# A change to a kernel

A Trainium2 kernel in Tile for eight cores. Each change is traced through the code before it is run; then its result is given, and at the end why.

## The inputs

From the reference program:

~~~python
kernel_name = 'mk_cond_resid_d1_seqx_r4_689616'
~~~

The reference program's inputs, by name, type and shape, before any split over the cores:

~~~text
x: bfloat16 [2, 1024, 256]
cond_1024: bfloat16 [2, 256]
L0_cond_w_q: bfloat16 [256, 256]
L0_cond_b_q: bfloat16 [256]
L0_cond_w_k: bfloat16 [256, 256]
L0_cond_b_k: bfloat16 [256]
L0_cond_w_v: bfloat16 [256, 256]
L0_cond_b_v: bfloat16 [256]
L0_cond_w_o: bfloat16 [256, 256]
L0_cond_b_o: bfloat16 [256]
L0_cond_w_f1: bfloat16 [256, 1024]
L0_cond_b_f1: bfloat16 [1024]
L0_cond_w_f2: bfloat16 [1024, 256]
L0_cond_b_f2: bfloat16 [256]
L0_cond_w_ada: bfloat16 [256, 1536]
L0_cond_b_ada: bfloat16 [1536]
~~~

## The kernel

This version passes the check below. Lines that stand in the diff are not repeated here, as marked.

~~~python
import math
import numpy as np
import concourse.bass as bass
import concourse.mybir as mybir
from concourse.libnrt import (
    TRN2_NUM_CORES_PER_NODE,
    PhysicalAddress,
    get_dma_mask_from_physical,
    logical_to_physical_core_id,
)
from concourse.kernels.custom_comms.operand import DstId, remote_transfer
AF = mybir.ActivationFunctionType
OP = mybir.AluOpType
AX = mybir.AxisListType
BF = mybir.dt.bfloat16
F32 = mybir.dt.float32
NODE = TRN2_NUM_CORES_PER_NODE
D, H, HD, FF = 256, 16, 16, 1024
P = 128
EPS = 1e-7
MAXT = float(np.float32(1.0 - 1e-5))
A = float(np.arctanh(np.float64(MAXT)))
LNA2 = 2.0 * math.log(A)
def _beta(a, b):
    return math.exp(math.lgamma(a) + math.lgamma(b) - math.lgamma(a + b))
C = _beta(HD / 2, 0.5) / _beta(D / 2, 0.5)
LNC = math.log(C)
TINY = 1e-18
# ... lines 29 to 34 stand in the diff
        "cond_1024": ("core_a", None),
    }
def _engines(ps, pd, taken, n):
    free = get_dma_mask_from_physical(ps, pd) & ~taken
    mine = [e for e in range(16) if free >> e & 1][:n]
    assert len(mine) == n
    return sum(1 << e for e in mine)
def kernel(tc, ins, outs):
    nc = tc.nc
    V, S, G, T = nc.vector, nc.scalar, nc.gpsimd, nc.tensor
    x_d = ins["x"]
    cond_d = ins["cond_1024"]
    w = lambda n: ins["L0_cond_" + n]
    out_d = outs[0]
    from contextlib import ExitStack
    ctx = ExitStack()
    with ctx:
        cp = ctx.enter_context(tc.tile_pool(name="const", bufs=1))
        wp = ctx.enter_context(tc.tile_pool(name="work", bufs=2))
        pp = ctx.enter_context(tc.tile_pool(name="probs", bufs=3))
# ... lines 55 to 69 stand in the diff
        bkqv = cp.tile([1, 3 * D], BF, name="bkqv")
# ... lines 71 to 77 stand in the diff
        nc.sync.dma_start(out=comb[:, :, 0:D], in_=w("w_f2").rearrange("(k p) n -> p k n", p=P))
        nc.sync.dma_start(out=wada[:, :, 512:1536], in_=wada_v[:, :, 512:1536])
        wo2 = cp.tile([P, 2, 512], BF, name="wo2")
        nc.sync.dma_start(out=wo2[:, :, 0:D], in_=w("w_o").rearrange("(k p) n -> p k n", p=P))
        bf1_r = cp.tile([1, FF], BF, name="bf1_r")
        nc.sync.dma_start(out=bf1_r[:], in_=w("b_f1").rearrange("(o n) -> o n", o=1))
        bo2 = cp.tile([P, 2, D], BF, name="bo2")
        nc.sync.dma_start(out=bo2[:, 0], in_=w("b_o").rearrange("(o n) -> o n", o=1).broadcast_to([P, D]))
        bf2 = cp.tile([P, 2, D], BF, name="bf2")
        nc.sync.dma_start(out=bf2[:, 0], in_=w("b_f2").rearrange("(o n) -> o n", o=1).broadcast_to([P, D]))
# ... lines 88 to 98 stand in the diff
                        pattern=[[HD, 8], [0, P]], channel_multiplier=-1)
        e4 = cp.tile([1, 4], BF, name="e4")
        V.memset(e4[:, 0:2], 0.0)
# ... lines 102 to 109 stand in the diff
        v_loc = kv[:, KW:KVW].rearrange("p (c h e) -> p c h e", c=2, h=H)
        V.memset(v_loc[:, :, :, HD:VW], 1.0)
        def kT(c):
            if c < 2:
                return kT_loc[:, :, c * P : (c + 1) * P]
            d, cc = (c - 2) // 2, c % 2
            return recv[:, d, 0:KW].rearrange("p (h n) -> p h n", h=2)[:, :, cc * P : (cc + 1) * P]
        def vv(c):
            if c < 2:
                return v_loc[:, c]
            d, cc = (c - 2) // 2, c % 2
            return recv[:, d, KW:KVW].rearrange("p (c h e) -> p c h e", c=2, h=H)[:, cc]
        def small(name, shape):
            return wp.tile([P] + shape, F32, name=name)
        def act(out, in_, func, scale=1.0, bias=0.0, **kw):
            return S.activation(out, in_, func, bias=bias, scale=scale, **kw)
        tt, ts, stt = V.tensor_tensor, V.tensor_scalar, V.scalar_tensor_tensor
        def dot(in0, in1, accum, name, scale=1.0):
            j = wp.tile([P, D], F32, name=name)
            V.tensor_tensor_reduce(out=j[:], in0=in0, in1=in1, scale=scale, scalar=0.0, op0=OP.mult, op1=OP.add, accum_out=accum)
        def norm2(in_, accum, name, eng):
            if eng is S:
                j = wp.tile([P, D], F32, name=name)
                act(j[:], in_, AF.Square, accum_out=accum)
            else:
                dot(in_, in_, accum, name)
# ... lines 136 to 213 stand in the diff
                for k in range(2):
# ... lines 215 to 292 stand in the diff
                    o = cp.tile([P, n, P], BF, name=name)
                    G.tensor_copy(o[:], src.unsqueeze(2).broadcast_to([P, n, P]))
                    return o
                condB = spread(condT[:], 2, "condB")
                def adaB(c0, name, bias=0.0):
                    pb = ps_m.tile([P, D], F32, name="pm")
                    for k in range(2):
                        T.matmul(pb[:], lhsT=condB[:, k, :], rhs=wada[:, k, c0 : c0 + D], start=(k == 0), stop=False)
                    T.matmul(pb[:], lhsT=ones[0:1, :], rhs=bada_r[0:1, c0 : c0 + D], start=False, stop=True)
                    o = cp.tile([P, D], BF, name=name)
# ... lines 303 to 310 stand in the diff
                pc = ps_m.tile([P, 16], F32, name="pm")
                for h in range(2):
                    cs = slice(768 + h * P, 768 + (h + 1) * P)
                    for k in range(2):
                        T.matmul(pc[:, h : h + 1], lhsT=wada[:, k, cs], rhs=condT[:, k : k + 1], start=(k == 0), stop=False, skip_group_check=True)
                    T.matmul(pc[:, h : h + 1], lhsT=bada_r[0:1, cs], rhs=ones[0:1, 0:1], start=False, stop=True, skip_group_check=True)
                for c in range(8):
                    T.matmul(pc[:, 2 + c : 3 + c], lhsT=bf1_r[0:1, c * P : (c + 1) * P], rhs=ones[0:1, 0:1], start=True, stop=True, skip_group_check=True)
# ... lines 319 to 324 stand in the diff
                    pw = ps_m.tile([P, 4, 2, P], BF, name="pm")
# ... lines 326 to 348 stand in the diff
                        T.matmul(pv[:, h, 0:1], lhsT=W[:, k, D + h * P : D + (h + 1) * P], rhs=cols[:, k : k + 1], start=(k == 0), stop=(k == 1), skip_group_check=True)
                    for c in range(8):
                        T.matmul(pv[:, h, 1:2], lhsT=comb[:, c, D + h * P : D + (h + 1) * P], rhs=cols[:, 2 + c : 3 + c], start=(c == 0), stop=(c == 7), skip_group_check=True)
                Wx = wk["Wx"] = cp.tile([P, 2, 3], BF, name="Wx")
                ts(Wx[:, :, 0], shc, 2.0, None, op0=OP.mult)
                ts(Wx[:, :, 1:3], pv[:], 2.0, None, op0=OP.mult)
                kr = cp.tile([P, 2, 3], F32, name="kr")
                tt(out=kr[:], in0=Wx[:], in1=shc.unsqueeze(2).broadcast_to([P, 2, 3]), op=OP.mult)
                krb = cp.tile([P, 4], BF, name="krb")
                krf = cp.tile([P, 4], F32, name="krf")
                tt(out=krf[:, 0:3], in0=kr[:, 0, :], in1=kr[:, 1, :], op=OP.add)
# ... lines 360 to 365 stand in the diff
                ts(kc[:, 0:2], pk[:, 0:2], 0.5, None, op0=OP.mult)
# ... lines 367 to 374 stand in the diff
                ts(c(5), c(5), 1.0, None, op0=OP.add)
                V.reciprocal(c(6), c(5))
                ts(c(7), c(6), 2.0, -1.0, op0=OP.mult, op1=OP.add)
                tt(out=c(8), in0=c(7), in1=c(4), op=OP.mult)
                tt(out=c(9), in0=c(7), in1=c(7), op=OP.mult)
                ts(c(10), c(8), xu2, 1.0, op0=OP.mult, op1=OP.add)
                stt(out=c(11), in0=c(9), scalar=x2_, in1=c(10), op0=OP.mult, op1=OP.add)
                tt(out=c(12), in0=c(10), in1=c(9), op=OP.add)
                tt(out=c(13), in0=c(8), in1=omx2, op=OP.mult)
# ... lines 384 to 390 stand in the diff
                last = t == 1
                Q = S if last else V
                X = xt[:, t, :]
                def psum(shape, dt=F32):
                    if last:
                        return ps_s.tile(shape, dt, name="s")
                    return ps_m.tile(shape, dt, name="pm")
                Ov = O[t][:].rearrange("p (h e) -> p h e", h=H)
                lz = small("lz", [H])
                act(lz[:], Ov[:, :, HD], AF.Ln)
                sqo = wp.tile([P, H, HD], F32, name="sqo")
# ... lines 402 to 418 stand in the diff
                for h in range(2):
                    T.transpose(po[:, h, :], ov[:, h * P : (h + 1) * P], ident[:])
                oT = wp.tile([P, 2, P], BF, name="oT")
                V.tensor_copy(oT[:], po[:])
                pw = psum([P, 512])
                for k in range(2):
                    T.matmul(pw[:], lhsT=oT[:, k, :], rhs=wo2[:, k, :], start=(k == 0), stop=(k == 1))
                ss = small("ssa", [3])
                u = wp.tile([P, D], F32, name="u")
                stt(out=u[:], in0=pw[:, D:512], scalar=so[:, 1:2], in1=bo2[:, 1], op0=OP.mult, op1=OP.add)
                yo = wp.tile([P, D], F32, name="yo")
                stt(out=yo[:], in0=pw[:, 0:D], scalar=so[:, 1:2], in1=bo2[:, 0], op0=OP.mult, op1=OP.add)
                norm2(u[:], ss[:, 1:2], "j1", Q)
# ... lines 432 to 438 stand in the diff
                else:
                    ts(num[:], X, al, None, op0=OP.mult)
                stt(out=num[:], in0=u[:], scalar=be, in1=num[:], op0=OP.mult, op1=OP.add)
                g = small("lnb", [24])
# ... lines 443 to 451 stand in the diff
                tt(out=c(4), in0=c(4), in1=c(5), op=OP.subtract)
                V.reciprocal(c(5), c(4))
                tt(out=c(6), in0=c(2), in1=c(5), op=OP.mult)
                ts(c(7), c(0), -1.0, 1.0, op0=OP.mult, op1=OP.add)
                st2 = small("bn2", [6])
                mv2 = small("mv2", [2])
                V.bn_stats(out=st2[:], in_=num[:])
                V.bn_aggr(out=mv2[:], in_=st2[:])
                xs = wp.tile([P, D], BF, name="xs")
# ... lines 461 to 466 stand in the diff
                for h in range(2):
                    T.transpose(pm2[:, h, :], xs[:, h * P : (h + 1) * P], ident[:])
                xsT = wp.tile([P, 2, P], BF, name="xsT")
                V.tensor_copy(xsT[:], pm2[:])
                pf = psum([P, 512])
                for k in range(2):
                    T.matmul(pf[:], lhsT=xsT[:, k, :], rhs=wk["W"][:, k, :], start=(k == 0), stop=(k == 1))
                px = ps_m.tile([P, 3], F32, name="pm")
                for k in range(2):
                    T.matmul(px[:], lhsT=xsT[:, k, :], rhs=wk["Wx"][:, k, :], start=(k == 0), stop=(k == 1))
                q2 = small("q2", [4])
                norm2(xs[:], q2[:, 0:1], "j1", Q)
                dot(pf[:, D:512], xs[:], q2[:, 1:2], "j2")
# ... lines 480 to 495 stand in the diff
                tt(out=gz[:], in0=zz[:], in1=wk["gmB"][:], op=OP.mult)
                ss = small("ssb", [4])
                u2 = wp.tile([P, D], F32, name="u2")
                stt(out=u2[:], in0=gz[:], scalar=c(18), in1=bf2[:, 1], op0=OP.mult, op1=OP.add)
                f2 = wp.tile([P, D], F32, name="f2")
                stt(out=f2[:], in0=zz[:], scalar=c(18), in1=bf2[:, 0], op0=OP.mult, op1=OP.add)
                norm2(u2[:], ss[:, 1:2], "j1", Q)
                norm2(f2[:], ss[:, 0:1], "j2", Q)
# ... lines 504 to 510 stand in the diff
                    act(nn[:], num[:], AF.Identity, scale=al2)
                else:
                    ts(nn[:], num[:], al2, None, op0=OP.mult)
                stt(out=nn[:], in0=u2[:], scalar=be2, in1=nn[:], op0=OP.mult, op1=OP.add)
                stt(out=gath[:, 0, t, :], in0=nn[:], scalar=rec2, in1=X, op0=OP.mult, op1=OP.add)
            def send(t):
                for arm in tc.SwitchCoreId([mybir.EngineType.Pool], n=2 * NODE):
                    rank = arm.logical % 8
                    ps = arm.pa.phys
                    pd = logical_to_physical_core_id(arm.logical - rank, arm.node_id_4, trn_type="TRN2")
                    if rank:
                        pa_ = PhysicalAddress.from_phys(pd)
                        cc.remote_dma_fused([remote_transfer(dst_ids=[DstId(rid=pa_.rid, pnc=pa_.pnc)],
                                                             dma_engine_mask=_engines(ps, pd, 0, 8),
                                                             remote_sem=sem_y[t].sem, src=gath[:, 0, t], dst=gath[:, rank, t])])
                    else:
# ... lines 527 to 536 stand in the diff
~~~

## The check

Each version is built for the chip and then run in the instruction-level simulator with its race detector on. The run must end, and the outputs must be finite and agree with the reference within bounds. A version can fail by a data race, a semaphore race, a deadlock, NaN or inf, wrong values, a read of memory that it has not written, or a refusal by the build. The simulator fills memory that was never written with NaN and refuses most reads of bytes that still belong to an earlier tile. Tile gives a tile its slot at its first write; tiles of one tag take their slots in the order in which the code first writes them, while other ready work may be reordered; a deadlock over slots is found when the kernel is built. The race detector takes semaphore waits and drains, with what follows from them, as order. Queue order serves between TensorE's matmuls and transposes, except in the row-tile case below; on another engine it does not order a compute instruction's write after an earlier compute instruction's read, whatever the distance. It also counts as data races, when nothing orders them, two engines on one PSUM bank and 32-partition quadrant, reads included; two matmuls from different row tiles of one tiling mode into one bank and quadrant; and two Pool instructions in which different Q7 cores both read or both write the same 16 partitions, the cores being counted from each operand's start partition. A wait on an engine's compute instruction covers its earlier compute instructions. Most reads of SBUF or PSUM bytes last written under another tensor's name are refused, padding included.

## Change 1, to the kernel above

~~~diff
--- before.py
+++ after.py
@@ -29,6 +29,7 @@
 VW = HD + 1
 KW = 2 * 256
 KVW = KW + 2 * H * VW
+WARM = 36
 def input_shard_spec():
     return {
         "x": ("core_a", ("core_b", "hbm"), None),
@@ -55,15 +56,15 @@
         ps_s = ctx.enter_context(tc.tile_pool(name="ps_s", bufs=2, space=bass.MemoryType.PSUM))
         ps_o = ctx.enter_context(tc.tile_pool(name="ps_o", bufs=1, space=bass.MemoryType.PSUM))
         ps_m = ctx.enter_context(tc.tile_pool(name="ps_m", bufs=2, space=bass.MemoryType.PSUM))
-        S.preload_act_table_set("natural_log_exp_and_others")
         xt = cp.tile([P, 2, D], BF, name="xt")
         xv = x_d[0].rearrange("(t p) d -> p t d", p=P)
         nc.sync.dma_start(out=xt[:], in_=xv)
-        condT = cp.tile([P, 2], BF, name="condT")
-        S.dma_start(out=condT[:], in_=cond_d.rearrange("o (k p) -> p (o k)", p=P))
         wada = cp.tile([P, 2, 6 * D], BF, name="wada")
         wada_v = w("w_ada").rearrange("(k p) n -> p k n", p=P)
         S.dma_start(out=wada[:, :, 0:512], in_=wada_v[:, :, 0:512])
+        condT = cp.tile([P, 2], BF, name="condT")
+        S.dma_start(out=condT[:], in_=cond_d.rearrange("o (k p) -> p (o k)", p=P))
+        S.preload_act_table_set("natural_log_exp_and_others")
         bada_r = cp.tile([1, 6 * D], BF, name="bada_r")
         nc.sync.dma_start(out=bada_r[:], in_=w("b_ada").rearrange("(o n) -> o n", o=1))
         wkqv = cp.tile([P, 2, 3 * D], BF, name="wkqv")
@@ -71,7 +72,7 @@
         for i, n in enumerate("kqv"):
             nc.sync.dma_start(out=wkqv[:, :, i * D : (i + 1) * D], in_=w("w_" + n).rearrange("(k p) n -> p k n", p=P))
         for i, n in enumerate("kqv"):
-            S.dma_start(out=bkqv[:, i * D : (i + 1) * D], in_=w("b_" + n).rearrange("(o n) -> o n", o=1))
+            nc.sync.dma_start(out=bkqv[:, i * D : (i + 1) * D], in_=w("b_" + n).rearrange("(o n) -> o n", o=1))
         wf1 = cp.tile([P, 2, FF], BF, name="wf1")
         nc.sync.dma_start(out=wf1[:], in_=w("w_f1").rearrange("(k p) n -> p k n", p=P))
         comb = cp.tile([P, 8, 512], BF, name="comb")
@@ -88,11 +89,13 @@
         ones = cp.tile([P, P], BF, name="ones")
         V.memset(ones[:], 1.0)
         ident = cp.tile([P, P], BF, name="ident")
-        G.memset(ident[:], 1.0)
+        hmask = cp.tile([P, 8, P], BF, name="hmask")
+        V.memset(ident[:], 1.0)
+        V.memset(hmask[:], 1.0)
         G.affine_select(out=ident[:], in_=ident[:], compare_op=OP.is_equal, fill=0.0, base=0,
                         pattern=[[-1, P]], channel_multiplier=1)
-        hmask = cp.tile([P, 8, P], BF, name="hmask")
-        V.memset(hmask[:], 1.0)
+        gath = cp.tile([P, 8, 2, D], BF, name="gath")
+        V.memset(gath[:], 0.0)
         G.affine_select(out=hmask[:], in_=hmask[:], compare_op=OP.is_ge, fill=0.0, base=0,
                         pattern=[[-HD, 8], [0, P]], channel_multiplier=1)
         G.affine_select(out=hmask[:], in_=hmask[:], compare_op=OP.is_ge, fill=0.0, base=HD - 1,
@@ -102,8 +105,6 @@
         V.memset(e4[:, 2:4], 1.0)
         sh4 = cp.tile([P, 2, 4], BF, name="sh4")
         V.memset(sh4[:], 0.0)
-        gath = cp.tile([P, 8, 2, D], BF, name="gath")
-        G.memset(gath[:], 0.0)
         recv = cp.tile([P, 3, KVW], BF, name="recv")
         kv = cp.tile([P, KVW], BF, name="kv")
         kT_loc = kv[:, 0:KW].rearrange("p (h n) -> p h n", h=2)
@@ -136,78 +137,58 @@
         with tc.collective(replica_groups=[list(range(8))], shared_outs=[recv[:], gath[:]], sems=3) as cc:
             sem_kv, sem_y0, sem_y1 = cc.sems
             sem_y = [sem_y0, sem_y1]
-            pa = ps_m.tile([P, 4], F32, name="pm")
-            for j in range(4):
-                for k in range(2):
-                    T.matmul(pa[:, j : j + 1], lhsT=wada[:, k, j * P : (j + 1) * P], rhs=condT[:, k : k + 1], start=(k == 0), stop=False, skip_group_check=True)
-                T.matmul(pa[:, j : j + 1], lhsT=bada_r[0:1, j * P : (j + 1) * P], rhs=ones[0:1, 0:1], start=False, stop=True, skip_group_check=True)
-            sc1 = cp.tile([P, 2], F32, name="sc1")
+            manual = tc.manual_schedule(engines={mybir.EngineType.PE, mybir.EngineType.Activation, mybir.EngineType.DVE, mybir.EngineType.Pool})
+            manual.__enter__()
+            warm = ps_m.tile([P, P], F32, name="pm")
+            for i in range(WARM):
+                T.matmul(warm[:], lhsT=ones[:], rhs=ones[:], start=True, stop=True)
             bn = cp.tile([P, 2, 6], F32, name="bn1")
             mv = cp.tile([P, 2, 2], F32, name="mv1")
             x2 = cp.tile([P, 2], F32, name="x2")
             xc = cp.tile([P, 2, D], BF, name="xc")
-            for t in range(2):
-                V.bn_stats(out=bn[:, t, :], in_=xt[:, t, :])
-                V.bn_aggr(out=mv[:, t, :], in_=bn[:, t, :])
-                ts(xc[:, t, :], xt[:, t, :], mv[:, t, 0:1], None, op0=OP.subtract)
-                norm2(xt[:, t, :], x2[:, t : t + 1], "jx", S)
-            ts(sc1[:], pa[:, 2:4], 1.0, None, op0=OP.add)
-            V.tensor_copy(sh4[:, :, 0:2], pa[:, 0:2].unsqueeze(2).broadcast_to([P, 2, 2]))
-            sh2c = cp.tile([P, 2], BF, name="sh2c")
-            ts(sh2c[:], sh4[:, :, 0], 2.0, None, op0=OP.mult)
-            shsq = cp.tile([P, 2], BF, name="shsq")
-            tt(out=shsq[:], in0=sh4[:, :, 0], in1=sh4[:, :, 0], op=OP.mult)
-            xcT = cp.tile([P, 2, 2 * P], BF, name="xcT")
-            sqT = cp.tile([P, 2, 2 * P], BF, name="sqT")
-            py = [ps_s.tile([P, 1024], F32, name="s") for t in range(2)]
-            for t in range(2):
-                pT = ps_m.tile([P, 2, P], BF, name="pm")
-                for h in range(2):
-                    T.transpose(pT[:, h, :], xc[:, t, h * P : (h + 1) * P], ident[:])
-                tp = slice(t * P, (t + 1) * P)
-                ts(xcT[:, 0, tp], pT[:, 0, :], sc1[:, 0:1], None, op0=OP.mult)
-                act(xcT[:, 1, tp], pT[:, 1, :], AF.Identity, scale=sc1[:, 1:2])
-                tt(out=sqT[:, :, tp], in0=xcT[:, :, tp], in1=xcT[:, :, tp], op=OP.mult)
-            pn = ps_m.tile([P, 2, 2], F32, name="pm")
-            for t in range(2):
-                tp = slice(t * P, (t + 1) * P)
-                for h in range(2):
-                    T.matmul(pn[:, 0, t : t + 1], lhsT=xcT[:, h, tp], rhs=sh2c[:, h : h + 1], start=(h == 0), stop=(h == 1))
-                for h in range(2):
-                    T.matmul(pn[:, 1, t : t + 1], lhsT=sqT[:, h, tp], rhs=ones[:, 0:1], start=(h == 0), stop=(h == 1))
-            ps0 = ps_m.tile([P, 1], F32, name="pm")
-            for h in range(2):
-                T.matmul(ps0[:], lhsT=ones[:], rhs=shsq[:, h : h + 1], start=(h == 0), stop=(h == 1))
-            s12 = cp.tile([P, 2, 2], F32, name="s12")
-            V.tensor_copy(s12[:], pn[:])
-            s0 = cp.tile([P, 1], F32, name="s0")
-            V.tensor_copy(s0[:], ps0[:])
             sm = small("lna", [12, 2])
             lnx, n1, d, L1, L2, e, vr, lnv, m1, lnM, w_, l2 = (sm[:, i, :] for i in range(12))
             rw = cp.tile([P, 2, 2], F32, name="rw")
             v_, si = rw[:, :, 0], rw[:, :, 1]
+            for t in range(2):
+                norm2(xt[:, t, :], x2[:, t : t + 1], "jx", S)
+                V.bn_stats(out=bn[:, t, :], in_=xt[:, t, :])
+            for t in range(2):
+                V.bn_aggr(out=mv[:, t, :], in_=bn[:, t, :])
+                ts(xc[:, t, :], xt[:, t, :], mv[:, t, 0:1], None, op0=OP.subtract)
             act(lnx, x2[:], AF.Ln, bias=TINY)
             act(n1, lnx, AF.Exp, scale=0.5)
             ts(d, n1, EPS, MAXT, op0=OP.max, op1=OP.min)
             act(L1, d, AF.Ln, scale=1.0, bias=1.0)
             act(L2, d, AF.Ln, scale=-1.0, bias=1.0)
+            pT = ps_m.tile([P, 2, 2 * P], BF, name="pm")
+            for t in range(2):
+                for h in range(2):
+                    T.transpose(pT[:, h, t * P : (t + 1) * P], xc[:, t, h * P : (h + 1) * P], ident[:])
+            pa = ps_m.tile([P, 4], F32, name="pm")
+            for j in (2, 3, 0, 1):
+                for k in range(2):
+                    T.matmul(pa[:, j : j + 1], lhsT=wada[:, k, j * P : (j + 1) * P], rhs=condT[:, k : k + 1], start=(k == 0), stop=False, skip_group_check=True)
+                T.matmul(pa[:, j : j + 1], lhsT=bada_r[0:1, j * P : (j + 1) * P], rhs=ones[0:1, 0:1], start=False, stop=True, skip_group_check=True)
+            sc1 = cp.tile([P, 2], F32, name="sc1")
+            sh2c = cp.tile([P, 2], BF, name="sh2c")
+            shsq = cp.tile([P, 2], BF, name="shsq")
+            xcT = cp.tile([P, 2, 2 * P], BF, name="xcT")
+            sqT = cp.tile([P, 2, 2 * P], BF, name="sqT")
             tt(out=L1, in0=L1, in1=L2, op=OP.subtract)
             V.reciprocal(L2, L1)
+            ts(sc1[:], pa[:, 2:4], 1.0, None, op0=OP.add)
             stt(out=e, in0=n1, scalar=EPS, in1=L2, op0=OP.max, op1=OP.mult)
+            V.tensor_copy(sh4[:, :, 0:2], pa[:, 0:2].unsqueeze(2).broadcast_to([P, 2, 2]))
             stt(out=vr, in0=e, scalar=4e-6, in1=e, op0=OP.mult, op1=OP.mult)
+            ts(xcT[:, 0, :], pT[:, 0, :], sc1[:, 0:1], None, op0=OP.mult)
+            act(xcT[:, 1, :], pT[:, 1, :], AF.Identity, scale=sc1[:, 1:2])
             tt(out=vr, in0=vr, in1=mv[:, :, 1], op=OP.add)
             act(lnv, vr, AF.Ln)
             act(v_, lnv, AF.Exp, scale=0.5)
-            stt(out=m1, in0=v_, scalar=s0[:], in1=s12[:, 0], op0=OP.mult, op1=OP.add)
-            tt(out=m1, in0=m1, in1=v_, op=OP.mult)
-            tt(out=m1, in0=m1, in1=s12[:, 1], op=OP.add)
-            act(lnM, m1, AF.Ln, bias=TINY)
-            stt(out=l2, in0=lnM, scalar=-LNA2, in1=lnv, op0=OP.add, op1=OP.max)
-            act(si, l2, AF.Exp, scale=0.5)
-            ts(l2, l2, -2.0 * LNC, None, op0=OP.add)
-            hl = cp.tile([P, 2, 2, 2], BF, name="hl")
-            V.tensor_copy(hl[:, :, :, 0], rw[:])
-            tt(out=hl[:, :, :, 1], in0=rw[:], in1=hl[:, :, :, 0], op=OP.subtract)
+            tt(out=shsq[:], in0=sh4[:, :, 0], in1=sh4[:, :, 0], op=OP.mult)
+            ts(sh2c[:], sh4[:, :, 0], 2.0, None, op0=OP.mult)
+            tt(out=sqT[:], in0=xcT[:], in1=xcT[:], op=OP.mult)
             rows4 = cp.tile([4, 3 * D], BF, name="rows4")
             for a, b in ((0, 512), (512, 768)):
                 pr4 = ps_m.tile([4, b - a], F32, name="pm")
@@ -215,78 +196,154 @@
                     T.matmul(pr4[:], lhsT=sh4[:, k, :], rhs=wkqv[:, k, a:b], start=(k == 0), stop=False)
                 T.matmul(pr4[:], lhsT=e4[:], rhs=bkqv[:, a:b], start=False, stop=True)
                 S.copy(rows4[:, a:b], pr4[:])
+            pn = ps_m.tile([P, 5], F32, name="pm")
+            for h in range(2):
+                T.matmul(pn[:, 4:5], lhsT=ones[:], rhs=shsq[:, h : h + 1], start=(h == 0), stop=(h == 1))
             for t in range(2):
-                for a, b in ((0, 512), (512, 768)):
-                    for k in range(2):
-                        T.matmul(py[t][:, a:b], lhsT=xcT[:, k, t * P : (t + 1) * P], rhs=wkqv[:, k, a:b], start=(k == 0), stop=False)
+                for h in range(2):
+                    T.matmul(pn[:, t : t + 1], lhsT=xcT[:, h, t * P : (t + 1) * P], rhs=sh2c[:, h : h + 1], start=(h == 0), stop=(h == 1))
+            pKQ = [ps_o.tile([P, 512], F32, name=f"O{t}") for t in range(2)]
+            pV = ps_s.tile([P, 2, D], F32, name="s")
+            pys = [(pKQ[0][:], 0, 0, 512), (pV[:, 0], 0, 512, 768), (pKQ[1][:], 1, 0, 512), (pV[:, 1], 1, 512, 768)]
+            for h in range(2):
+                T.matmul(pn[:, 2:3], lhsT=sqT[:, h, 0:P], rhs=ones[:, 0:1], start=(h == 0), stop=(h == 1))
+            for h in range(2):
+                T.matmul(pn[:, 3:4], lhsT=sqT[:, h, P : 2 * P], rhs=ones[:, 0:1], start=(h == 0), stop=(h == 1))
+            for i, (o, t, a, b) in enumerate(pys):
+                for k in range(2):
+                    T.matmul(o, lhsT=xcT[:, k, t * P : (t + 1) * P], rhs=wkqv[:, k, a:b], start=(k == 0 and i != 3), stop=False, skip_group_check=True)
+            s12 = cp.tile([P, 5], F32, name="s12")
+            V.tensor_copy(s12[:], pn[:])
+            stt(out=m1, in0=v_, scalar=s12[:, 4:5], in1=s12[:, 0:2], op0=OP.mult, op1=OP.add)
+            tt(out=m1, in0=m1, in1=v_, op=OP.mult)
+            tt(out=m1, in0=m1, in1=s12[:, 2:4], op=OP.add)
+            act(lnM, m1, AF.Ln, bias=TINY)
+            stt(out=l2, in0=lnM, scalar=-LNA2, in1=lnv, op0=OP.add, op1=OP.max)
+            act(si, l2, AF.Exp, scale=0.5)
+            hl = cp.tile([P, 2, 2, 2], BF, name="hl")
+            V.tensor_copy(hl[:, :, :, 0], rw[:])
+            tt(out=hl[:, :, :, 1], in0=rw[:], in1=hl[:, :, :, 0], op=OP.subtract)
             prT = ps_m.tile([4, 2, P], BF, name="pm")
             for t in range(2):
                 T.transpose(prT[:, t, :], hl[:, t].rearrange("p a b -> p (a b)"), ident[:])
             rowsT = cp.tile([4, 2, P], BF, name="rowsT")
             V.tensor_copy(rowsT[:], prT[:])
+            ts(l2, l2, -2.0 * LNC, None, op0=OP.add)
+            for o, t, a, b in pys:
+                T.matmul(o, lhsT=rowsT[:, t, :], rhs=rows4[:, a:b], start=False, stop=True, skip_group_check=True)
+            qm = [cp.tile([P, 2, 8, P], BF, name=f"qm{t}") for t in range(2)]
+            qT = [cp.tile([P, 2, P], BF, name=f"qT{t}") for t in range(2)]
+            src = {(t, n): (pKQ[t][:] if n == 2 else pV[:, t]) for t in range(2) for n in (1, 2)}
+            hsv, fac = {}, {}
             for t in range(2):
-                for a, b in ((0, 512), (512, 768)):
-                    T.matmul(py[t][:, a:b], lhsT=rowsT[:, t, :], rhs=rows4[:, a:b], start=False, stop=True)
-            qm = [cp.tile([P, 2, 8, P], BF, name=f"qm{t}") for t in range(2)]
-            def head_scale(t, a, n):
-                sq = wp.tile([P, n * D], BF, name=f"sqy{n}")
-                act(sq[:], py[t][:, a * D : (a + n) * D], AF.Square)
-                hs = small(f"hs{n}", [n, H])
+                for n in (1, 2):
+                    hsv[t, n] = (cp.tile([P, n * D], BF, name=f"sq{t}{n}"), cp.tile([P, n, H], F32, name=f"hs{t}{n}"),
+                                 cp.tile([P, n], F32, name=f"tot{t}{n}"), cp.tile([P, n, H], F32, name=f"f{t}{n}"))
+            def h_sq(t, n):
+                act(hsv[t, n][0][:], src[t, n], AF.Square)
+            def h_red(t, n):
+                sq, hs, tot, f = hsv[t, n]
                 V.tensor_reduce(out=hs[:].rearrange("p a h -> p (a h)"), in_=sq[:].rearrange("p (g e) -> p g e", e=HD), axis=AX.X, op=OP.add)
-                tot = small(f"tot{n}", [n])
                 V.tensor_reduce(out=tot[:], in_=hs[:], axis=AX.X, op=OP.add)
+            def h_ln(t, n):
+                sq, hs, tot, f = hsv[t, n]
                 act(hs[:], hs[:], AF.Ln, scale=1.0 / (A * A), bias=TINY)
                 act(tot[:], tot[:], AF.Ln, scale=1.0 / (A * A * C * C), bias=TINY)
+            def h_max(t, n):
+                sq, hs, tot, f = hsv[t, n]
                 stt(out=hs[:], in0=hs[:], scalar=l2[:, t : t + 1], in1=tot[:].unsqueeze(2).broadcast_to([P, n, H]), op0=OP.max, op1=OP.max)
-                f = small(f"f{n}", [n, H])
+            def h_exp(t, n):
+                sq, hs, tot, f = hsv[t, n]
                 act(f[:], hs[:], AF.Exp, scale=-0.5)
-                return f
-            def scaled(out, t, a, f):
-                tt(out=out, in0=py[t][:, a * D : (a + 1) * D].rearrange("p (h e) -> p h e", h=H), in1=f.unsqueeze(2).broadcast_to([P, H, HD]), op=OP.mult)
-            for t in range(2):
-                f = head_scale(t, 0, 2)
-                kq = wp.tile([P, 2, H, HD], BF, name="kq")
-                pq = ps_m.tile([P, 2, 2, P], BF, name="pm")
-                for a in range(2):
-                    scaled(kq[:, a], t, a, f[:, a, :])
-                    for h in range(2):
-                        T.transpose(pq[:, a, h, :], kq[:, a].rearrange("p h e -> p (h e)")[:, h * P : (h + 1) * P], ident[:])
-                S.copy(kT_loc[:, :, t * P : (t + 1) * P], pq[:, 0])
-                qT = wp.tile([P, 2, P], BF, name="qT")
-                V.tensor_copy(qT[:], pq[:, 1])
+            def h_mul(out, t, n, a):
+                tt(out=out, in0=src[t, n][:, a * D : (a + 1) * D].rearrange("p (h e) -> p h e", h=H),
+                   in1=hsv[t, n][3][:, a, :].unsqueeze(2).broadcast_to([P, H, HD]), op=OP.mult)
+            kq = [cp.tile([P, 2, H, HD], BF, name=f"kq{t}") for t in range(2)]
+            def h_tr(t, a):
+                pq = ps_m.tile([P, 2, P], BF, name="pm")
+                for h in range(2):
+                    T.transpose(pq[:, h, :], kq[t][:, a].rearrange("p h e -> p (h e)")[:, h * P : (h + 1) * P], ident[:])
+                return pq
+            def mask(eng, t, hg):
+                half, h0 = hg // 2, (hg % 2) * 4
+                eng.tensor_tensor(out=qm[t][:, half, h0 : h0 + 4], in0=qT[t][:, half].unsqueeze(1).broadcast_to([P, 4, P]), in1=hmask[:, h0 : h0 + 4], op=OP.mult)
+            h_sq(0, 2)
+            h_red(0, 2)
+            h_sq(0, 1)
+            h_sq(1, 2)
+            h_ln(0, 2)
+            h_red(0, 1)
+            h_max(0, 2)
+            h_exp(0, 2)
+            h_sq(1, 1)
+            h_mul(kq[0][:, 0], 0, 2, 0)
+            h_mul(kq[0][:, 1], 0, 2, 1)
+            pk = h_tr(0, 0)
+            pq = h_tr(0, 1)
+            h_red(1, 2)
+            h_ln(0, 1)
+            S.copy(kT_loc[:, :, 0:P], pk[:])
+            S.copy(qT[0][:], pq[:])
+            h_ln(1, 2)
+            mask(V, 0, 0)
+            h_max(0, 1)
+            h_exp(0, 1)
+            h_max(1, 2)
+            h_exp(1, 2)
+            mask(V, 0, 1)
+            mask(G, 0, 2)
+            mask(G, 0, 3)
+            h_mul(v_loc[:, 0, :, 0:HD], 0, 1, 0)
+            O = [None, None]
+            def scores(t, kp, hg):
+                half, h0 = hg // 2, (hg % 2) * 4
+                sp = ps_s.tile([P, 2, 512], F32, name="s")
+                for c in range(2):
+                    T.matmul(sp[:, c, :], lhsT=kT(2 * kp + c)[:, half, :], rhs=qm[t][:, half, h0 : h0 + 4, :].rearrange("p h q -> p (h q)"), start=True, stop=True)
+                return sp
+            def probs(sp):
+                pt = pp.tile([P, 2, 4, P], BF, name="pt")
+                act(pt[:].rearrange("p c h q -> p c (h q)"), sp[:], AF.Exp, scale=0.25)
+                return pt
+            def values(t, kp, hg, pt):
+                if O[t] is None:
+                    O[t] = ps_o.tile([P, H * VW], F32, name=f"O{t}")
+                for c in range(2):
+                    for hh in range(4):
+                        hd = hg * 4 + hh
+                        T.matmul(O[t][:, hd * VW : (hd + 1) * VW], lhsT=pt[:, c, hh, :], rhs=vv(2 * kp + c)[:, hd, :],
+                                 start=(kp == 0 and hg == 0 and c == 0 and hh == 0), stop=(kp == 3 and c == 1), skip_group_check=True)
+            def second_half():
+                h_mul(kq[1][:, 0], 1, 2, 0)
+                h_red(1, 1)
+                pk = h_tr(1, 0)
+                h_ln(1, 1)
+                S.copy(kT_loc[:, :, P : 2 * P], pk[:])
+                h_max(1, 1)
+                yield
+                h_exp(1, 1)
+                h_mul(v_loc[:, 1, :, 0:HD], 1, 1, 0)
+                exchange()
+                h_mul(kq[1][:, 1], 1, 2, 1)
+                pq = h_tr(1, 1)
+                V.tensor_copy(qT[1][:], pq[:])
+                yield
                 for hg in range(4):
-                    half, h0 = hg // 2, (hg % 2) * 4
-                    eng = V if t == 0 or hg < 2 else G
-                    eng.tensor_tensor(out=qm[t][:, half, h0 : h0 + 4], in0=qT[:, half].unsqueeze(1).broadcast_to([P, 4, P]), in1=hmask[:, h0 : h0 + 4], op=OP.mult)
-                fv = head_scale(t, 2, 1)
-                scaled(v_loc[:, t, :, 0:HD], t, 2, fv[:, 0, :])
-            for arm in tc.SwitchCoreId([mybir.EngineType.Pool], n=NODE):
-                ps = arm.pa.phys
-                taken, transfers = 0, []
-                for d in (1, 2, 3):
-                    pd = ps ^ d
-                    e = _engines(ps, pd, taken, 5)
-                    taken |= e
-                    pa_ = PhysicalAddress.from_phys(pd)
-                    transfers.append(remote_transfer(dst_ids=[DstId(rid=pa_.rid, pnc=pa_.pnc)], dma_engine_mask=e,
-                                                     remote_sem=sem_kv.sem, src=kv[:], dst=recv[:, d - 1, :]))
-                cc.remote_dma_fused(transfers)
-            cc.wait_inc(sem_kv, 15, acquire=[recv[:]])
-            O = [ps_o.tile([P, H * VW], F32, name=f"O{t}") for t in range(2)]
-            def attend(t, pairs):
-                for kp in pairs:
-                    for hg in range(4):
-                        half, h0 = hg // 2, (hg % 2) * 4
-                        sp = ps_s.tile([P, 2, 512], F32, name="s")
-                        for c in range(2):
-                            T.matmul(sp[:, c, :], lhsT=kT(2 * kp + c)[:, half, :], rhs=qm[t][:, half, h0 : h0 + 4, :].rearrange("p h q -> p (h q)"), start=True, stop=True)
-                        pt = pp.tile([P, 2, 4, P], BF, name="pt")
-                        act(pt[:].rearrange("p c h q -> p c (h q)"), sp[:], AF.Exp, scale=0.25)
-                        for c in range(2):
-                            for hh in range(4):
-                                hd = hg * 4 + hh
-                                T.matmul(O[t][:, hd * VW : (hd + 1) * VW], lhsT=pt[:, c, hh, :], rhs=vv(2 * kp + c)[:, hd, :],
-                                         start=(kp == 0 and hg == 0 and c == 0 and hh == 0), stop=(kp == 3 and c == 1), skip_group_check=True)
+                    mask(V, 1, hg)
+                    yield
+            def exchange():
+                for arm in tc.SwitchCoreId([mybir.EngineType.Pool], n=NODE):
+                    ps = arm.pa.phys
+                    taken, transfers = 0, []
+                    for d in (1, 2, 3):
+                        pd = ps ^ d
+                        e = _engines(ps, pd, taken, 5)
+                        taken |= e
+                        pa_ = PhysicalAddress.from_phys(pd)
+                        transfers.append(remote_transfer(dst_ids=[DstId(rid=pa_.rid, pnc=pa_.pnc)], dma_engine_mask=e,
+                                                         remote_sem=sem_kv.sem, src=kv[:], dst=recv[:, d - 1, :]))
+                    cc.remote_dma_fused(transfers)
+                cc.wait_inc(sem_kv, 15, acquire=[recv[:]])
             wk = {}
             def weights():
                 def spread(src, n, name):
@@ -303,8 +360,11 @@
                     ts(o[:], pb[:], bias, None, op0=OP.add)
                     return o
                 gaB = adaB(512, "gaB")
+                yield
                 wk["scB"] = adaB(1024, "scB", 1.0)
+                yield
                 wk["gmB"] = gmB = adaB(1280, "gmB")
+                yield
                 G.tensor_tensor(out=wo2[:, :, D:512], in0=wo2[:, :, 0:D], in1=gaB[:].unsqueeze(1).broadcast_to([P, 2, D]), op=OP.mult)
                 G.tensor_tensor(out=bo2[:, 1], in0=bo2[:, 0], in1=gaB[:], op=OP.mult)
                 G.tensor_tensor(out=bf2[:, 1], in0=bf2[:, 0], in1=gmB[:], op=OP.mult)
@@ -319,6 +379,7 @@
                 cols = cp.tile([P, 10], BF, name="cols")
                 V.tensor_copy(cols[:], pc[:, 0:10])
                 shc, b1c = cols[:, 0:2], cols[:, 2:10]
+                yield
                 shB = spread(shc, 2, "shB")
                 b1B = spread(b1c, 8, "b1B")
                 for b in range(2):
@@ -326,23 +387,30 @@
                     for i in range(4):
                         for h in range(2):
                             T.transpose(pw[:, i, h, :], wf1[:, h, (b * 4 + i) * P : (b * 4 + i + 1) * P], ident[:])
+                        if i % 2:
+                            yield
                     V.tensor_copy(comb[:, b * 4 : (b + 1) * 4, D:512], pw[:].rearrange("p i h n -> p i (h n)"))
                 W = wk["W"] = cp.tile([P, 2, 512], BF, name="W12G")
                 for h in range(2):
                     pg = ps_m.tile([P, 512], F32, name="pm")
                     for c in range(8):
                         T.matmul(pg[:], lhsT=comb[:, c, D + h * P : D + (h + 1) * P], rhs=comb[:, c, :], start=(c == 0), stop=(c == 7))
+                        if c % 2:
+                            yield
                     V.tensor_copy(W[:, h, :], pg[:])
                 b1W = wk["b1W"] = cp.tile([P, D], F32, name="b1W")
                 pb = ps_m.tile([P, D], F32, name="pm")
                 for c in range(8):
                     T.matmul(pb[:], lhsT=b1B[:, c, :], rhs=comb[:, c, 0:D], start=(c == 0), stop=(c == 7))
+                    if c % 4 == 3:
+                        yield
                 V.tensor_copy(b1W[:], pb[:])
                 shW = wk["shW"] = cp.tile([P, D], F32, name="shW")
                 pb = ps_m.tile([P, D], F32, name="pm")
                 for k in range(2):
                     T.matmul(pb[:], lhsT=shB[:, k, :], rhs=W[:, k, 0:D], start=(k == 0), stop=(k == 1))
                 V.tensor_copy(shW[:], pb[:])
+                yield
                 pv = ps_m.tile([P, 2, 2], F32, name="pm")
                 for h in range(2):
                     for k in range(2):
@@ -360,6 +428,7 @@
                 j8 = cp.tile([P, 8], F32, name="j8")
                 V.tensor_tensor_reduce(out=j8[:], in0=b1c, in1=b1c, scale=1.0, scalar=0.0, op0=OP.mult, op1=OP.add, accum_out=krf[:, 3:4])
                 V.tensor_copy(krb[:], krf[:])
+                yield
                 pk = ps_m.tile([P, 4], F32, name="pm")
                 T.matmul(pk[:], lhsT=ones[:], rhs=krb[:], start=True, stop=True)
                 kc = wk["kc"] = cp.tile([P, 4], F32, name="kc")
@@ -367,8 +436,10 @@
                 V.tensor_copy(kc[:, 2:4], pk[:, 2:4])
             def mobius(z, ss, xu2, x2_, omx2):
                 c = lambda i: z[:, i : i + 1]
+                yield
                 act(z[:, 0:2], ss, AF.Ln, bias=TINY)
                 stt(out=c(2), in0=c(0), scalar=LNA2, in1=c(1), op0=OP.max, op1=OP.subtract)
+                yield
                 act(c(3), c(2), AF.Exp, scale=-0.5, bias=LNA2 / 2)
                 act(c(4), c(1), AF.Exp, scale=-0.5)
                 act(c(5), c(3), AF.Exp, scale=-2.0)
@@ -384,7 +455,7 @@
                 ts(c(11), c(11), EPS, None, op0=OP.max)
                 V.reciprocal(c(14), c(11))
                 ts(c(15), c(9), -1.0, 1.0, op0=OP.mult, op1=OP.add)
-                return c(12), c(13), c(11), c(14), c(15)
+                return [c(12), c(13), c(11), c(14), c(15)]
             omx = cp.tile([P, 2], F32, name="omx")
             ts(omx[:], x2[:], -1.0, 1.0, op0=OP.mult, op1=OP.add)
             def epilogue(t):
@@ -402,17 +473,21 @@
                 act(sqo[:], Ov[:, :, 0:HD], AF.Square)
                 ho = small("ho", [3, H])
                 V.tensor_reduce(out=ho[:, 0], in_=sqo[:], axis=AX.X, op=OP.add)
+                yield
                 act(ho[:, 0], ho[:, 0], AF.Ln, scale=1.0 / (A * A), bias=TINY)
                 stt(out=ho[:, 1], in0=lz[:], scalar=2.0, in1=ho[:, 0], op0=OP.mult, op1=OP.max)
                 fo = small("fo", [H])
+                yield
                 act(fo[:], ho[:, 1], AF.Exp, scale=-0.5)
                 o = wp.tile([P, H, HD], BF, name="o")
                 tt(out=o[:], in0=Ov[:, :, 0:HD], in1=fo[:].unsqueeze(2).broadcast_to([P, H, HD]), op=OP.mult)
                 tt(out=ho[:, 2], in0=ho[:, 0], in1=ho[:, 1], op=OP.subtract)
                 so = small("so", [2])
+                yield
                 act(ho[:, 2], ho[:, 2], AF.Exp, accum_out=so[:, 0:1])
                 act(so[:, 0:1], so[:, 0:1], AF.Ln, bias=TINY)
                 ts(so[:, 0:1], so[:, 0:1], 2 * LNC, None, op0=OP.max)
+                yield
                 act(so[:, 1:2], so[:, 0:1], AF.Exp, scale=-0.5)
                 ov = o[:].rearrange("p h e -> p (h e)")
                 po = psum([P, 2, P], BF)
@@ -432,7 +507,7 @@
                 norm2(yo[:], ss[:, 0:1], "j2", Q)
                 dot(X, u[:], ss[:, 2:3], "j3", 2.0)
                 z = small("za", [16])
-                al, be, den, rec, omy = mobius(z, ss[:, 0:2], ss[:, 2:3], x2[:, t : t + 1], omx[:, t : t + 1])
+                al, be, den, rec, omy = yield from mobius(z, ss[:, 0:2], ss[:, 2:3], x2[:, t : t + 1], omx[:, t : t + 1])
                 num = wp.tile([P, D], F32, name="num")
                 if last:
                     act(num[:], X, AF.Identity, scale=al)
@@ -443,9 +518,11 @@
                 c = lambda i: g[:, i : i + 1]
                 tt(out=c(0), in0=omy, in1=omx[:, t : t + 1], op=OP.mult)
                 ts(c(0), c(0), rec, 1.0 - 1e-6, op0=OP.mult, op1=OP.min)
+                yield
                 act(c(1), c(0), AF.Ln, scale=-1.0, bias=1.0)
                 act(c(2), c(1), AF.Exp, scale=0.5)
                 ts(c(3), c(2), MAXT, None, op0=OP.min)
+                yield
                 act(c(4), c(3), AF.Ln, scale=1.0, bias=1.0)
                 act(c(5), c(3), AF.Ln, scale=-1.0, bias=1.0)
                 tt(out=c(2), in0=c(2), in1=den, op=OP.mult)
@@ -461,6 +538,7 @@
                 stt(out=xs[:], in0=num[:], scalar=mv2[:, 0:1], in1=wk["scB"][:], op0=OP.subtract, op1=OP.mult)
                 stt(out=c(8), in0=c(6), scalar=4e-6, in1=c(6), op0=OP.mult, op1=OP.mult)
                 tt(out=c(8), in0=c(8), in1=mv2[:, 1:2], op=OP.add)
+                yield
                 act(c(9), c(8), AF.Ln)
                 act(c(10), c(9), AF.Exp, scale=0.5)
                 pm2 = psum([P, 2, P], BF)
@@ -480,16 +558,20 @@
                 vi, kc = c(10), wk["kc"]
                 stt(out=g[:, 11:13], in0=kc[:, 0:2], scalar=vi, in1=px[:, 0:2], op0=OP.mult, op1=OP.add)
                 stt(out=g[:, 11:13], in0=g[:, 11:13], scalar=vi, in1=q2[:, 0:2], op0=OP.mult, op1=OP.add)
+                yield
                 act(c(13), c(11), AF.Ln, bias=TINY)
                 stt(out=c(13), in0=c(13), scalar=-LNA2, in1=c(9), op0=OP.add, op1=OP.max)
+                yield
                 act(c(14), c(13), AF.Exp, scale=0.5)
                 stt(out=c(15), in0=kc[:, 2:3], scalar=vi, in1=px[:, 2:3], op0=OP.mult, op1=OP.add)
                 zz = wp.tile([P, D], F32, name="zz")
                 stt(out=zz[:], in0=wk["shW"][:], scalar=vi, in1=pf[:, 0:D], op0=OP.mult, op1=OP.add)
                 stt(out=c(16), in0=kc[:, 3:4], scalar=c(14), in1=c(15), op0=OP.mult, op1=OP.add)
                 stt(out=c(16), in0=c(16), scalar=c(14), in1=c(12), op0=OP.mult, op1=OP.add)
+                yield
                 act(c(17), c(16), AF.Ln, scale=1.0 / (A * A), bias=TINY)
                 tt(out=c(17), in0=c(17), in1=c(13), op=OP.max)
+                yield
                 act(c(18), c(17), AF.Exp, scale=-0.5)
                 stt(out=zz[:], in0=wk["b1W"][:], scalar=c(14), in1=zz[:], op0=OP.mult, op1=OP.add)
                 gz = wp.tile([P, D], F32, name="gz")
@@ -504,7 +586,7 @@
                 dot(num[:], u2[:], ss[:, 2:3], "j3", 2.0)
                 tt(out=ss[:, 3:4], in0=ss[:, 2:3], in1=rec, op=OP.mult)
                 z = small("zb", [16])
-                al2, be2, den2, rec2, _ = mobius(z, ss[:, 0:2], ss[:, 3:4], c(7), c(0))
+                al2, be2, den2, rec2, _ = yield from mobius(z, ss[:, 0:2], ss[:, 3:4], c(7), c(0))
                 tt(out=al2, in0=al2, in1=rec, op=OP.mult)
                 nn = wp.tile([P, D], F32, name="nn")
                 if last:
@@ -527,10 +609,25 @@
                         cc.wait_inc(sem_y[t], 7 * 8, acquire=[gath[:]])
                 ov = out_d.rearrange("b (r t p) d -> p (b r) t d", t=2, p=P)
                 nc.sync.dma_start(out=ov[:, :, t], in_=gath[:, :, t])
-            attend(0, [0, 1, 2, 3])
-            weights()
-            epilogue(0)
-            attend(1, [0, 1, 2, 3])
-            epilogue(1)
+            import itertools
+            steps = [(t, kp, hg) for t in range(2) for kp in range(4) for hg in range(4)]
+            side = [itertools.chain(second_half(), weights()), epilogue(0)]
+            nxt = scores(*steps[0])
+            for i, st in enumerate(steps):
+                cur, nxt = nxt, scores(*steps[i + 1]) if i + 1 < len(steps) else None
+                pt = probs(cur)
+                for _ in range(2 if i < 16 else 1):
+                    next(side[0], None)
+                if i == 16:
+                    for _ in side[0]:
+                        pass
+                if i >= 16:
+                    next(side[1], None)
+                values(*st, pt)
+            manual.__exit__(None, None, None)
+            for _ in side[1]:
+                pass
+            for _ in epilogue(1):
+                pass
             send(0)
             send(1)
~~~

### Trace

1. Hunks in order.
   - WARM = 36 is added.
   - The preload and the condT DMA move after the wada DMA.
   - The bkqv loads move to the sync queue.
   - The memsets of ident and gath go to Vector, and hmask is written earlier.
   - Inside the collective, `tc.manual_schedule` fixes the order on PE, Activation, DVE and Pool. Warm-up matmuls use tag "pm". Tiles pT, pa, pr4 and pn use "pm".
   - pKQ takes tags "O0" and "O1" of ps_o, and pV takes tag "s" of ps_s.
   - The K/Q/V head scaling is split into `h_*` steps. The second token half becomes a generator, `second_half`, with `exchange` inside it.
   - `weights`, `mobius` and `epilogue` get yields.
   - The last hunk interleaves scores, probs, side steps and values over 32 steps.

2. Moved loads and memsets. condT, wada and bkqv keep their tiles and sources; only the queue or its order changes. Vector writes `ident` and `hmask` whole before the `G.affine_select` lines that read them, and gath is written by `V.memset(gath[:], 0.0)` before the collective shares it. The operands are bf16 in SBUF and legal for Vector. These close on the tracked write-read pairs.

3. PSUM space. ps_s has two slots sized by the [P, 2, 512] F32 scores tile, 4 KiB each, so four banks. ps_o has O0 and O1, where pKQ is 512 x 4 = 2048 bytes and O is 272 x 4 = 1088 bytes, so one bank each. ps_m has two slots of one bank; its largest new tiles are pr4 at 2048 bytes and pT at 2 x 256 x 2 = 1024 bytes. The total is eight banks, which fits.

4. Do the "pm" tiles deadlock in a fixed order? warm takes one slot and pT the other. pa takes warm's slot, since nothing reads warm. The first pr4 needs one slot back: pa's frees after the copy into sh4, which pr4 reads anyway, and pT's after `ts(xcT[:, 0, :]...` and the Identity activation. Both need sc1, which needs pa, and pa is earlier on PE. The second pr4 needs pT's readers, `ts(xcT[:, 0, :]...` on Vector and the Identity activation, both traced earlier. pn needs the first rows4 copy. prT needs a slot from the second rows4 copy. Each release depends only on instructions traced earlier, so no cycle appears here.

5. Accumulation bits in pV's bank. pys index 1 writes pV[:, 0] with start on k == 0, and index 3 writes pV[:, 1] in the same bank with `i != 3` false, so it never starts. The Trainium skill's PSUM page states that a start clears the bits of the whole 2 KiB bank over the written quadrants, and that a later matmul without it overwrites where bits are clear. Index 1's clear leaves columns 256 to 511 clear, so index 3's first matmul overwrites and its second adds. The later rank-4 matmuls have start=False and add. In pn each column's group is finished before the next start, and cleared bits do not change data. The values are right.

6. Slots of "O0" and "O1". pKQ[0] is last read by `h_mul(kq[0][:, 1], 0, 2, 1)`, before the loop, and O[0] is first written by values at i = 0. pKQ[1] is last read by `h_mul(kq[1][:, 1], 1, 2, 1)`, in the second side step of i = 0, and O[1] is first written at i = 16. There is no cycle.

7. Slots of "s". pV holds one until `h_mul(v_loc[:, 1, :, 0:HD], 1, 1, 0)`, in i = 0's second side step. scores(steps[0]) takes the other. scores(steps[1]) is issued on PE before that multiply, so it needs the first scores tile back. That tile frees after `probs(cur)`, whose activation needs only scores(steps[0]) and earlier Activation work. h_tr(1, 0) follows on PE, and the pV release follows from Activation and Vector. scores(steps[2]) then finds slots. No deadlock closes here.

8. Who writes what the first scores matmuls read? steps[0] = (0, 0, 0), so half = 0 and h0 = 0. In `scores`, c runs 0 and 1 and lhsT is `kT(2 * kp + c)`, that is kT(0) and kT(1). For c < 2, kT returns `kT_loc[:, :, c * P : (c + 1) * P]`, so c = 1 reads columns 128 to 255 of each half. The only K write before the loop is `S.copy(kT_loc[:, :, 0:P], pk[:])`, which covers columns 0 to 127.

9. Where are columns 128 to 255 written? By `S.copy(kT_loc[:, :, P : 2 * P], pk[:])` in `second_half`. A generator's body does not run at `itertools.chain(second_half(), weights())`; it starts at the first `next(side[0], None)`. That call is in i = 0, after `nxt = scores(*steps[0])`, after `scores(*steps[1])` and after `probs(cur)`. So both scores(0, 0, 0) and scores(0, 0, 1) are recorded before the write. Tile's dependency becomes write-after-read: the copy waits for the scores, not the reverse. The fixed PE order confirms it, since h_tr(1, 0), which feeds the copy, stands behind both scores on PE.

10. Could another write cover these bytes first? kv is one tile of the bufs=1 pool. `V.memset(v_loc[:, :, :, HD:VW], 1.0)` touches only the part from KW = 512 on. The lines between kv's creation and the definition of kT are printed, and none sets kT_loc. recv and gath are other tiles. The K half [0, 128:256] is therefore never written when steps 0 and 1 read it, on any schedule. The NaN-filled bytes are what the matmul into sp[:, 1, :] reads.

11. Same question for V. vv(1) is read by values(steps[0]), which follows the two side steps of i = 0, where `h_mul(v_loc[:, 1...` runs. That order is right. Only K is late.

12. Remaining places. `exchange` sends kv after both K copies and both V multiplies are recorded. qm[1] is written by the mask steps in i = 1 and 2, well before scores for t = 1 at i = 15. side[0] is emptied at i = 16, so wk is complete before epilogue(0) uses it. mask on Pool reads SBUF only. The inside of `manual_schedule` and SwitchCoreId under it is not shown.

13. Weighing. The read of kT_loc[:, 0, 128:256] by the c = 1 matmul of each of the first two scores calls before any write is certain on every schedule. It is met before any output exists. The forecast is an unwritten-memory read, with NaN as the nearest alternative label.

Verdict before the run: it reads memory that it has not written, or goes out of bounds (chance of passing: 4 in 100).

### Result

The version read memory that it had not written, or went out of bounds.

~~~text
concourse.bass_interp.WorkerFailure: Worker process crashed during simulation: 1 (exit code 1), 2 (exit code 1), 3 (exit code 1), 4 (exit code 1), 5 (exit code 1), 6 (exit code 1), 7 (exit code 1), 8 (exit code 1)
Worker 1 raised RuntimeError: Attempt to read data for sbuf tensor kv_159 (id: 25) accessed memory that's uninitialized
(The other workers' errors are in this exception's `raised`, and on stderr.)
~~~

## Trying a fix

Steps 8 to 10 found this fault. The message's `kv_159` is the tile `kv`: `scores(*steps[0])` reads its K columns 128 to 255 before the first `next(side[0], None)` starts `second_half`. Taking that one step ahead of the first scores supplies the copy.

~~~diff
--- before.py
+++ after.py
@@ -613,4 +613,5 @@
             steps = [(t, kp, hg) for t in range(2) for kp in range(4) for hg in range(4)]
             side = [itertools.chain(second_half(), weights()), epilogue(0)]
+            next(side[0])
             nxt = scores(*steps[0])
             for i, st in enumerate(steps):
~~~

The first part of `second_half` ends at its yield after the K copy, and all its inputs are made before the loop. `h_tr(1, 0)` needs a "pm" slot that `S.copy(kT_loc[:, :, 0:P], pk[:])` frees. In i = 0 the next step writes V before `values`, and pV's release needs no later scores, so the two "s" slots close no cycle. The main risk is a race or slot fault that the crash hid. Chance of passing: 85 in 100.

The patched version passed the check.

That confirms that tracing the K copy ahead of the first scores closes the fault, and that under this check the patched order has no race or slot fault; it was not run on a chip. The patch cures the fault. The second half's K transposes now stand before step 0's scores on TensorE, as they must, since those scores read the K that the transposes supply. Each later side step moves one call earlier; the rest of the interleaving stays.

## Why change 1 failed

The deciding rule, from the code: Tile draws a dependency in the order in which accesses are traced, so a write traced after a read can only be made to wait for it. Before the change, the loop over both token halves wrote all of the local K before any call of `attend`. A chip would be harmed too: by the code, the first two steps would use leftover SBUF bytes as keys for the second 128 tokens, giving wrong scores (not run).

The trace in hindsight. The forecast was right. Steps 8 to 10 decided it. The message confirms the tensor, but not which columns or instruction. Step 12's count holds for the failing version: the first two `next` calls, at i = 0, reach the first two yields, and qm[1]'s four masks follow, two at i = 1 and two at i = 2. In the patched version one mask falls at i = 0, two at i = 1 and one at i = 2, still well before scores for t = 1 at i = 15. Step 12 left `manual_schedule` open as not shown; the patched version passes with it in place, so it brought no fault under this check.

To carry over. When a producer moves into a Python generator interleaved with a software-pipelined consumer, list every slice that each consumer step reads, the first prefetched steps above all, and check that its write is traced before that step.
